# Loading the FFN weights: DRAM staging removed, SBUF placement and views of the weight tensor reworked

A Trainium2 kernel in raw Bass, reviewed for correctness before it was run.

## The reference

~~~python
import numpy as np
import jax
import jax.numpy as jnp
def _softmax(x, axis=-1):
    return jax.nn.softmax(x, axis=axis)
def _gelu(x):
    return jax.nn.gelu(x, approximate=True)
def _silu(x):
    return jax.nn.silu(x)
def _sigmoid(x):
    return jax.nn.sigmoid(x)
def _layernorm(x, axis=-1, eps=1e-05):
    m = jnp.mean(x, axis=axis, keepdims=True)
    v = jnp.var(x, axis=axis, keepdims=True)
    return (x - m) / jnp.sqrt(v + eps)
def _scatter_add(tgt, idx, src, axis=0):
    return tgt.at[idx].add(src)
def _segment_sum(src, seg, n):
    return jax.ops.segment_sum(src, seg, n)
kernel_name = 'mk_xattn_ffn_d1_seqx_r4_77f853'
def setup_inputs(seed: int=0):
    np.random.seed(seed)
    _w = jnp.asarray
    def _rec_inputs():
        import jax
        import jax.numpy as jnp
        _rk = jax.random.key(seed)
        x = 7.22e-05 + 1 * jax.random.normal(jax.random.fold_in(_rk, 1), (8, 256, 256), jnp.float32)
        _lenS = 256 - jax.random.randint(jax.random.fold_in(_rk, 7), (8,), 0, max(1, 256 // 4) + 1, jnp.int32)
        _lenS2 = 256 - jax.random.randint(jax.random.fold_in(_rk, 8), (8,), 0, max(1, 256 // 4) + 1, jnp.int32)
        _ctx_1024P = jax.random.normal(jax.random.fold_in(_rk, 11), (8, 16, 256), jnp.float32)
        _ctx_1024c = jax.random.dirichlet(jax.random.fold_in(_rk, 511), 0.3 * jnp.ones((16,), jnp.float32), (8, 256))
        _ctx_1024t = jnp.einsum('bsk,bkd->bsd', _ctx_1024c, _ctx_1024P)
        _ctx_1024t = _ctx_1024t * jax.lax.rsqrt(jnp.mean(jnp.square(_ctx_1024t)) + 1e-12) * 0.953939
        ctx_1024 = 4.13588e-05 + 0.999923 * (_ctx_1024t + 0.3 * jax.random.normal(jax.random.fold_in(_rk, 611), (8, 256, 256), jnp.float32))
        _validS = jnp.arange(256)[None, :] < _lenS[:, None]
        _validS2 = jnp.arange(256)[None, :] < _lenS2[:, None]
        _causal = jnp.tril(jnp.ones((256, 256), dtype=bool))
        mask_BxS2_ik1 = jnp.where(jnp.broadcast_to(_validS2[:, :], (8, 256)), 1, 0).astype(jnp.int32)
        return (x, ctx_1024, mask_BxS2_ik1)
    x, ctx_1024, mask_BxS2_ik1 = _rec_inputs()
    def _L0_xattn_setup():
        import jax, jax.numpy as jnp
        import numpy as np
        import math
        B, T, EMB = (4, 512, 256)
        PAD_TAIL = 64
        key = jax.random.key(seed)
        kq, kk, kv = jax.random.split(key, 3)
        query = jax.random.normal(kq, (B, T, EMB), dtype=jnp.float32)
        k = jax.random.normal(kk, (B, T, EMB), dtype=jnp.float32)
        value = jax.random.normal(kv, (B, T, EMB), dtype=jnp.float32)
        attention_mask = jnp.concatenate([jnp.ones((B, T - PAD_TAIL), dtype=jnp.int32), jnp.zeros((B, PAD_TAIL), dtype=jnp.int32)], axis=1)
        return {'query': query, 'key': k, 'value': value, 'attention_mask': attention_mask}
    _L0_xattn_all = _L0_xattn_setup()
    _L0_xattn_in = {k: v for k, v in _L0_xattn_all.items() if k in ()}
    del _L0_xattn_all
    def _L0_ffn_setup():
        import jax, jax.numpy as jnp
        import numpy as np
        D_IN, D_HID = (256, 1024)
        def _ternary(key, shape):
            return jax.random.randint(key, shape, -1, 2).astype(jnp.float32)
        def _tlin(x, w, s):
            return jnp.einsum('bsi,oi->bso', x, w) * s
        key = jax.random.key(seed)
        ks = jax.random.split(key, 12)
        inv = lambda fan: 1.0 / np.sqrt(fan).astype(np.float32)
        return {'x': jax.random.normal(ks[0], (4, 512, D_IN), dtype=jnp.float32), 'w1_w': _ternary(ks[1], (D_HID, D_IN)), 'w1_s': jax.random.uniform(ks[2], (D_HID,), dtype=jnp.float32) * inv(D_IN), 'w2_w': _ternary(ks[3], (D_HID, D_IN)), 'w2_s': jax.random.uniform(ks[4], (D_HID,), dtype=jnp.float32) * inv(D_IN), 'h1_w': _ternary(ks[5], (D_HID, D_HID)), 'h1_s': jax.random.uniform(ks[6], (D_HID,), dtype=jnp.float32) * inv(D_HID), 'h2_w': _ternary(ks[7], (D_HID, D_HID)), 'h2_s': jax.random.uniform(ks[8], (D_HID,), dtype=jnp.float32) * inv(D_HID), 'w3_w': _ternary(ks[9], (D_IN, D_HID)), 'w3_s': jax.random.uniform(ks[10], (D_IN,), dtype=jnp.float32) * inv(D_HID)}
    _L0_ffn_all = _L0_ffn_setup()
    _L0_ffn_in = {k: v for k, v in _L0_ffn_all.items() if k in ('w1_w', 'w1_s', 'w2_w', 'w2_s', 'h1_w', 'h1_s', 'h2_w', 'h2_s', 'w3_w', 'w3_s')}
    del _L0_ffn_all
    return {'x': x, 'ctx_1024': ctx_1024, 'mask_BxS2_ik1': mask_BxS2_ik1, 'L0_ffn_w1_w': _L0_ffn_in['w1_w'], 'L0_ffn_w1_s': _L0_ffn_in['w1_s'], 'L0_ffn_w2_w': _L0_ffn_in['w2_w'], 'L0_ffn_w2_s': _L0_ffn_in['w2_s'], 'L0_ffn_h1_w': _L0_ffn_in['h1_w'], 'L0_ffn_h1_s': _L0_ffn_in['h1_s'], 'L0_ffn_h2_w': _L0_ffn_in['h2_w'], 'L0_ffn_h2_s': _L0_ffn_in['h2_s'], 'L0_ffn_w3_w': _L0_ffn_in['w3_w'], 'L0_ffn_w3_s': _L0_ffn_in['w3_s']}
def reference(x, ctx_1024, mask_BxS2_ik1, L0_ffn_w1_w, L0_ffn_w1_s, L0_ffn_w2_w, L0_ffn_w2_s, L0_ffn_h1_w, L0_ffn_h1_s, L0_ffn_h2_w, L0_ffn_h2_s, L0_ffn_w3_w, L0_ffn_w3_s):
    import jax
    import jax.numpy as jnp
    def _L0_xattn_ref(query, key, value, attention_mask):
        import jax, jax.numpy as jnp
        import numpy as np
        import math
        B, T, EMB = (4, 512, 256)
        PAD_TAIL = 64
        Bq, Tq, emb = query.shape
        Tk = key.shape[1]
        scale = 1.0 / math.sqrt(emb)
        scores = jnp.einsum('bqd,bkd->bqk', query, key) * scale
        neg_inf = jnp.float32(-jnp.inf)
        if Tq == Tk:
            causal = jnp.triu(jnp.ones((Tq, Tk), dtype=bool), k=1)
            scores = jnp.where(causal[None, :, :], neg_inf, scores)
        key_pad = (attention_mask == 0)[:, None, :]
        scores = jnp.where(key_pad, neg_inf, scores)
        attn = jax.nn.softmax(scores, axis=-1)
        out = jnp.einsum('bqk,bkd->bqd', attn, value)
        return out
    def _L0_ffn_ref(x, w1_w, w1_s, w2_w, w2_s, h1_w, h1_s, h2_w, h2_s, w3_w, w3_s):
        import jax, jax.numpy as jnp
        import numpy as np
        D_IN, D_HID = (256, 1024)
        def _ternary(key, shape):
            return jax.random.randint(key, shape, -1, 2).astype(jnp.float32)
        def _tlin(x, w, s):
            return jnp.einsum('bsi,oi->bso', x, w) * s
        h = jax.nn.silu(_tlin(x, w1_w, w1_s)) * _tlin(x, w2_w, w2_s)
        h = jax.nn.gelu(_tlin(h, h1_w, h1_s), approximate=False)
        h = jax.nn.gelu(_tlin(h, h2_w, h2_s), approximate=False)
        return _tlin(h, w3_w, w3_s)
    x = x + _L0_xattn_ref(_layernorm(x, axis=-1), ctx_1024, ctx_1024, mask_BxS2_ik1)
    x = x + _L0_ffn_ref(_layernorm(x, axis=-1), L0_ffn_w1_w, L0_ffn_w1_s, L0_ffn_w2_w, L0_ffn_w2_s, L0_ffn_h1_w, L0_ffn_h1_s, L0_ffn_h2_w, L0_ffn_h2_s, L0_ffn_w3_w, L0_ffn_w3_s)
    return x
_drawn_inputs = setup_inputs
def setup_inputs(seed=0):
    import zlib
    import numpy as np
    out = dict(_drawn_inputs(seed))
    spreads = {}
    factors = {}
    for name, (base, spread) in spreads.items():
        noise = np.random.default_rng([zlib.crc32(name.encode()), seed]).standard_normal(out[name].shape)
        drawn = base * np.exp(spread * noise) if base else spread * noise
        out[name] = jnp.asarray(drawn.astype(out[name].dtype))
    for name, factor in factors.items():
        out[name] = (out[name] * factor).astype(out[name].dtype)
    return out
~~~

## The kernel before

This version passed the check below.

~~~python
from contextlib import ExitStack
import concourse.bass as bass
from concourse import mybir
F32 = mybir.dt.float32
F32R = mybir.dt.float32r
BF16 = mybir.dt.bfloat16
I32 = mybir.dt.int32
U16 = mybir.dt.uint16
ALU = mybir.AluOpType
ACT = mybir.ActivationFunctionType
RADD = bass.bass_isa.ReduceOp.add
P = 128
BATCH, SEQ, EMB, HID = 8, 256, 256, 1024
PAIR = 2
TOK = PAIR * SEQ
TILES = BATCH // PAIR
ROWS = TOK // P
EC = EMB // P
HC = HID // P
KEYS = P + SEQ
EPS = 1e-5
SCALE = float(EMB) ** -0.5
MASKED = -1.5e38
FLOOR = -1.0e37
PIECE = 1024
GU_P = 2 * EC * HID // PIECE
H_P = HC * HID // PIECE
DOWN_P = HC * EMB // PIECE
PIECES = GU_P + 2 * H_P + DOWN_P
GATE_UP_A, GATE_UP_B, HID1A, HID1B, HID1C, HID2A, HID2B, HID2C, DOWN = range(9)
HID1_CHUNKS = {HID1A: (0, 3), HID1B: (3, 5), HID1C: (5, 8)}
HID2_CHUNKS = {HID2A: (0, 3), HID2B: (3, 5), HID2C: (5, 8)}
SPANS = {GATE_UP_A: (0, GU_P // 2), GATE_UP_B: (GU_P // 2, GU_P), DOWN: (PIECES - DOWN_P, PIECES)}
SPANS.update({seg: (GU_P + a, GU_P + b) for seg, (a, b) in HID1_CHUNKS.items()})
SPANS.update({seg: (GU_P + H_P + a, GU_P + H_P + b) for seg, (a, b) in HID2_CHUNKS.items()})
RING = 6
CH = 3 * HC
def xattn_ffn(nc, x, ctx_rows_d, ctx_cols_d, mask_d, weights_d, scales_d, down_scale_d, out):
    staged_d = nc.dram_tensor("weights_staged", [PIECES, P, PIECE], F32).ap()
    x_v = x.rearrange("(t r p) d -> t p r d", p=P, r=ROWS)
    ctx_v = ctx_rows_d.rearrange("(t r p) d -> t p r d", p=P, r=ROWS)
    out_v = out.rearrange("(t r p) d -> t p r d", p=P, r=ROWS)
    stack = ExitStack()
    with stack:
        def sb(name, shape, dt=F32):
            return stack.enter_context(nc.sbuf_tensor(name, shape, dt))
        def sem(name):
            return stack.enter_context(nc.semaphore(name))
        weights = sb("weights", [P, PIECES, PIECE], F32R)
        h_hi = [sb(f"h_hi{n}", [P, HC, TOK], F32R) for n in range(2)]
        h_lo = [sb(f"h_lo{n}", [P, HC, TOK], F32R) for n in range(2)]
        xn_hi = sb("xn_hi", [P, EC, TOK], F32R)
        xn_lo = sb("xn_lo", [P, EC, TOK], F32R)
        x_in = sb("x_in", [P, ROWS, EMB])
        x_attn = sb("x_attn", [P, ROWS, EMB])
        residual = sb("residual", [P, ROWS, EMB])
        ctx_rows = sb("ctx_rows", [P, ROWS, EMB])
        ctx_cols = sb("ctx_cols", [P, EC, TOK])
        mask = sb("mask", [P, PAIR, KEYS])
        work = sb("work", [P, ROWS * EMB])
        turned = sb("turned", [P, EC * TOK])
        gate = sb("gate", [P, 2, TOK])
        act32 = sb("act32", [P, 3, TOK])
        down_scale = sb("down_scale", [P, EMB])
        scales = sb("scales", [P, 4, HC])
        ident = sb("ident", [P, P])
        tri = sb("tri", [P, P])
        scaled = sb("scaled", [P, 2, EMB])
        low_sums = sb("low_sums", [P, PIECES])
        seg_flags = sb("seg_flags", [P, len(SPANS)])
        stats = sb("stats", [P, ROWS, 6])
        mean_var = sb("mean_var", [P, ROWS, 2])
        var_eps = sb("var_eps", [P, ROWS])
        rstd = sb("rstd", [P, ROWS])
        minus_half = sb("minus_half", [P, ROWS])
        row_max = sb("row_max", [P, ROWS])
        neg_max = sb("neg_max", [P, ROWS])
        row_sum = sb("row_sum", [P, ROWS])
        zero_col = sb("zero_col", [P, 1])
        table_out = sb("table_out", [P, 2])
        inv_sum = sb("inv_sum", [P, ROWS])
        xn = work[:].rearrange("p (r d) -> p r d", r=ROWS)
        probs = work[:, 0:PAIR * KEYS].rearrange("p (b k) -> p b k", b=PAIR)
        q_cols = turned[:].rearrange("p (b c t) -> p b c t", b=PAIR, c=EC)
        test_out = scaled[:].rearrange("p n d -> p (n d)").bitcast(BF16)
        probs_t = turned[:, 0:PAIR * KEYS].rearrange("p (b k) -> p b k", b=PAIR)
        gate_scale, up_scale, h1_scale, h2_scale = (scales[:, n] for n in range(4))
        att = [stack.enter_context(nc.psum_tensor(f"att{n}", [P, 512], F32)) for n in range(2)]
        ring = [stack.enter_context(nc.psum_tensor(f"ring{n}", [P, 512], F32)) for n in range(RING)]
        staged = [sem(f"staged{n}") for n in range(PIECES)]
        loaded = [sem(f"loaded{n}") for n in range(PIECES)]
        scales_in = sem("scales_in")
        down_scale_in = sem("down_scale_in")
        x_loaded = [sem(f"x_loaded{b}") for b in range(PAIR)]
        ctx_cols_in = sem("ctx_cols_in")
        ctx_rows_in = sem("ctx_rows_in")
        mask_loaded = sem("mask_loaded")
        out_stored = sem("out_stored")
        ident_made = sem("ident_made")
        idle_made = sem("idle_made")
        tri_made = sem("tri_made")
        pool_step = sem("pool_step")
        rstd_ready = sem("rstd_ready")
        flag_ready = sem("flag_ready")
        low_summed = sem("low_summed")
        q_evacuated = sem("q_evacuated")
        probs_ready = sem("probs_ready")
        xn_hi_ready = sem("xn_hi_ready")
        residual_set = sem("residual_set")
        gate_done = sem("gate_done")
        hi_done = sem("hi_done")
        gelu_done = sem("gelu_done")
        stats_step = sem("stats_step")
        moments = sem("moments")
        xn_ready = sem("xn_ready")
        maxed = sem("maxed")
        mask_step = sem("mask_step")
        mask_made = sem("mask_made")
        neg_ready = sem("neg_ready")
        inv_ready = sem("inv_ready")
        probs_evac = [sem(f"probs_evac{b}") for b in range(PAIR)]
        x_attn_done = sem("x_attn_done")
        xn_split = sem("xn_split")
        gated = sem("gated")
        hi_made = sem("hi_made")
        split = sem("split")
        down_free = sem("down_free")
        result_done = sem("result_done")
        q_turned = sem("q_turned")
        scores_done = sem("scores_done")
        probs_turned = sem("probs_turned")
        attended = sem("attended")
        xn_turned = sem("xn_turned")
        gate_mm = sem("gate_mm")
        up_mm = sem("up_mm")
        hid_mm = sem("hid_mm")
        down_mm = sem("down_mm")
        def key_cols(q):
            return slice(0, P) if q == 0 else slice(P, KEYS)
        block = stack.enter_context(nc.Block())
        @block.sync
        def _(sp):
            def load_queries(t):
                for b in range(PAIR):
                    rows = slice(2 * b, 2 * b + 2)
                    sp.dma_start(x_in[:, rows], x_v[t][:, rows]).then_inc(x_loaded[b], 16)
            def load_keys(t):
                sp.dma_start(ctx_cols[:], ctx_cols_d[t]).then_inc(ctx_cols_in, 16)
            def load_mask(t):
                sp.dma_start(mask[:].bitcast(I32), mask_d[t].partition_broadcast(P)).then_inc(mask_loaded, 16)
            def load_values(t):
                sp.dma_start(ctx_rows[:], ctx_v[t]).then_inc(ctx_rows_in, 16)
            def load_next(t):
                sp.wait_ge(x_attn_done, ROWS * t)
                load_queries(t)
                load_keys(t)
                load_mask(t)
                load_values(t)
            def stage(n):
                sp.dma_start(staged_d[n], weights_d[n]).then_inc(staged[n], 16)
            def load_piece(n):
                sp.wait_ge(staged[n], 16)
                sp.dma_start(weights[:, n].bitcast(F32), staged_d[n]).then_inc(loaded[n], 16)
            def store(t):
                for r in range(ROWS):
                    sp.wait_ge(result_done, ROWS * t + r + 1)
                    sp.dma_start(out_v[t][:, r], residual[:, r]).then_inc(out_stored, 16)
            load_queries(0)
            load_keys(0)
            load_mask(0)
            stage(0)
            stage(1)
            load_values(0)
            load_piece(0)
            sp.dma_start(scales[:], scales_d).then_inc(scales_in, 16)
            load_piece(1)
            ahead = 2
            for n in range(2, 2 + ahead):
                stage(n)
            for n in range(2, PIECES):
                load_piece(n)
                if n + ahead < PIECES:
                    stage(n + ahead)
                if n == SPANS[HID1A][0]:
                    sp.dma_start(down_scale[:], down_scale_d.partition_broadcast(P)).then_inc(down_scale_in, 16)
                if n == SPANS[HID1B][0]:
                    sp.wait_ge(x_attn_done, ROWS)
                    load_queries(1)
                if n == SPANS[HID1C][1] - 1:
                    load_keys(1)
                    load_mask(1)
                    load_values(1)
            with sp.Fori(0, TILES - 2) as t:
                load_next(t + 2)
                store(t)
            for t in range(TILES - 2, TILES):
                store(t)
            sp.wait_ge(out_stored, 16 * ROWS * TILES)
        @block.gpsimd
        def _(pool):
            steps = [0]
            def chain(ins):
                ins.then_inc(pool_step, 1)
                steps[0] += 1
                pool.wait_ge(pool_step, steps[0])
            chain(nc.gpsimd.memset(ident[:], 0.0))
            nc.gpsimd.affine_select(out=ident[:], in_=ident[:], compare_op=ALU.not_equal, fill=1.0, base=0,
                                    pattern=[[-1, P]], channel_multiplier=1).then_inc(ident_made, 1)
            nc.gpsimd.memset(minus_half[:], -0.5).then_inc(ident_made, 1)
            chain(nc.gpsimd.memset(tri[:], 0.0))
            nc.gpsimd.affine_select(out=tri[:], in_=tri[:], compare_op=ALU.is_ge, fill=MASKED, base=0,
                                    pattern=[[-1, P]], channel_multiplier=1).then_inc(tri_made, 1)
            pool.wait_ge(ident_made, 2)
            def make_rstd(t, norm, rows=range(ROWS)):
                pool.wait_ge(moments, ROWS * (2 * t + norm) + rows[-1] + 1)
                cols = slice(rows[0], rows[-1] + 1)
                chain(nc.gpsimd.tensor_scalar(var_eps[:, cols], mean_var[:, cols, 1], 1.0, EPS, ALU.mult, ALU.add))
                nc.gpsimd.tensor_tensor(rstd[:, cols], var_eps[:, cols], minus_half[:, cols], op=ALU.pow
                                        ).then_inc(rstd_ready, len(rows))
            def combine_flag(seg):
                first, end = SPANS[seg]
                pool.wait_ge(low_summed, end)
                while end - first > 1:
                    h = (end - first) // 2
                    chain(nc.gpsimd.tensor_tensor(low_sums[:, first:first + h], low_sums[:, first:first + h],
                                                  low_sums[:, end - h:end], op=ALU.add))
                    end -= h
                nc.gpsimd.partition_all_reduce(seg_flags[:, seg:seg + 1], low_sums[:, first:first + 1], P, RADD
                                               ).then_inc(flag_ready, 1)
            make_rstd(0, 0, range(0, 2))
            make_rstd(0, 0, range(2, ROWS))
            make_rstd(0, 1, range(0, 2))
            combine_flag(GATE_UP_A)
            make_rstd(0, 1, range(2, ROWS))
            combine_flag(GATE_UP_B)
            combine_flag(HID1A)
            combine_flag(HID1B)
            make_rstd(1, 0)
            for seg in (HID1C, HID2A, HID2B, HID2C):
                combine_flag(seg)
            make_rstd(1, 1)
            combine_flag(DOWN)
            for t in range(2, TILES):
                make_rstd(t, 0)
                make_rstd(t, 1)
        @block.scalar
        def _(act):
            def test_piece(n):
                act.wait_ge(loaded[n], 16)
                if n:
                    act.wait_ge(low_summed, n)
                low = weights[:, n].bitcast(U16)[:, 0:2 * PIECE:2]
                nc.scalar.activation(test_out, low, ACT.Copy, accum_out=low_sums[:, n:n + 1]
                                     ).then_inc(low_summed, 1)
            def evacuate_q(t):
                for b in range(PAIR):
                    act.wait_ge(q_turned, PAIR * t + b + 1)
                    nc.scalar.activation(turned[:, b * 512:(b + 1) * 512], att[b][:], ACT.Copy, scale=SCALE
                                         ).then_inc(q_evacuated, 1)
            def exponentials(t):
                for n in range(ROWS):
                    b, cols = n // 2, key_cols(n % 2)
                    if n % 2 == 0:
                        act.wait_ge(neg_ready, PAIR * t + b + 1)
                    nc.scalar.activation(probs[:, b, cols], probs[:, b, cols], ACT.Exp, bias=neg_max[:, n:n + 1],
                                         accum_out=row_sum[:, n:n + 1]).then_inc(probs_ready, 1)
            def split_xn(t):
                for b in range(PAIR):
                    act.wait_ge(xn_turned, PAIR * t + b + 1)
                    nc.scalar.activation(xn_hi[:, :, b * SEQ:(b + 1) * SEQ],
                                         att[b][:].rearrange("p (c t) -> p c t", c=EC), ACT.Copy
                                         ).then_inc(xn_hi_ready, 1)
            def set_residual(t):
                act.wait_ge(x_attn_done, ROWS * (t + 1))
                if not isinstance(t, int) or t > 0:
                    act.wait_ge(out_stored, 16 * ROWS * t)
                nc.scalar.activation(residual[:], x_attn[:], ACT.Copy).then_inc(residual_set, 1)
            def hi_part(t, c):
                act.wait_ge(gated, HC * t + c + 1)
                nc.scalar.activation(h_hi[0][:, c], act32[:, c % 3], ACT.Copy).then_inc(hi_done, 1)
            def first_layer(t, tests=()):
                for c in range(HC + 1):
                    if c < HC:
                        act.wait_ge(gate_mm, HC * t + c + 1)
                        if c >= 2 or not isinstance(t, int) or t > 0:
                            act.wait_ge(gated, HC * t + c - 1)
                        nc.scalar.activation(gate[:, c % 2], ring[2 * c % RING][:], ACT.Silu,
                                             scale=gate_scale[:, c:c + 1]).then_inc(gate_done, 1)
                    if c >= 1:
                        hi_part(t, c - 1)
                    if c in (0, 2, 4) and tests:
                        test_piece(tests.pop(0))
            def gelu(t, layer, c):
                n = HC * (layer + 1) + c
                scale = (h1_scale, h2_scale)[layer]
                act.wait_ge(hid_mm, 2 * HC * t + HC * layer + c + 1)
                act.wait_ge(split, CH * t + n - 2)
                nc.scalar.activation(act32[:, n % 3], ring[(2 * HC + HC * layer + c) % RING][:], ACT.Gelu,
                                     scale=scale[:, c:c + 1]).then_inc(gelu_done, 1)
            def tile(t, tests=None, more=True):
                tests = tests or {}
                first_layer(t, tests.get("first layer", []))
                for layer in range(2):
                    for c in range(HC):
                        gelu(t, layer, c)
                        if (layer, c) == (0, 1):
                            set_residual(t)
                        for n in tests.get((layer, c), []):
                            test_piece(n)
                        if more and (layer, c) == (0, HID1_CHUNKS[HID1B][1] - 1):
                            evacuate_q(t + 1)
                        if more and (layer, c) == (0, HC - 1):
                            exponentials(t + 1)
                if more:
                    split_xn(t + 1)
                    load_table(1, ACT.Silu)
            def load_table(n, function):
                nc.scalar.activation(table_out[:, n:n + 1], zero_col[:], function)
            act.wait_ge(down_free, ROWS)
            load_table(0, ACT.Exp)
            evacuate_q(0)
            exponentials(0)
            act.wait_ge(probs_turned, PAIR)
            nc.scalar.activation(probs_t[:, 1], att[1][:, 0:KEYS], ACT.Copy).then_inc(probs_evac[1], 1)
            load_table(1, ACT.Silu)
            for n in range(*SPANS[GATE_UP_A]):
                test_piece(n)
            split_xn(0)
            for n in range(*SPANS[GATE_UP_B]):
                test_piece(n)
            act.wait_ge(scales_in, 16)
            tests = {"first layer": list(range(*SPANS[HID1A]))}
            after = ((0, 0), (0, 0), (0, 1), (0, 1), (0, 2), (0, 4), (0, 5), (0, 6),
                     (1, 0), (1, 1), (1, 2), (1, 3), (1, 3), (1, 5), (1, 6))
            for n, at in zip(range(SPANS[HID1B][0], PIECES), after, strict=True):
                tests.setdefault(at, []).append(n)
            tile(0, tests)
            with act.Fori(1, TILES - 1) as t:
                tile(t)
            tile(TILES - 1, more=False)
        @block.vector
        def _(dve):
            def norm_stats(r, src):
                nc.vector.bn_stats(out=stats[:, r], in_=src[:, r]).then_inc(stats_step, 1)
            def wait_stats(t, norm, r):
                dve.wait_ge(stats_step, ROWS * (2 * t + norm) + r + 1)
            def norm_moments(r):
                nc.vector.bn_aggr(out=mean_var[:, r], in_=stats[:, r]).then_inc(moments, 1)
            def normalise(t, norm, src, r):
                if r % 2 == 0:
                    dve.wait_ge(moments, ROWS * (2 * t + norm) + r + 2)
                    dve.wait_ge(rstd_ready, ROWS * (2 * t + norm) + (r + 2 if isinstance(t, int) and t == 0 else ROWS))
                nc.vector.tensor_scalar(xn[:, r], src[:, r], mean_var[:, r, 0:1], rstd[:, r:r + 1],
                                        ALU.subtract, ALU.mult).then_inc(xn_ready, 1)
            def make_mask(t):
                dve.wait_ge(mask_loaded, 16 * (t + 1))
                nc.vector.tensor_scalar(mask[:], mask[:].bitcast(I32), 0.0, MASKED, ALU.is_equal, ALU.mult
                                        ).then_inc(mask_step, 1)
                dve.wait_ge(mask_step, t + 1)
                for b in range(PAIR):
                    for at in (0, KEYS - P):
                        ins = nc.vector.tensor_tensor(mask[:, b, at:at + P], mask[:, b, at:at + P], tri[:],
                                                      op=ALU.add)
                ins.then_inc(mask_made, 1)
            def wait_scores(t):
                dve.wait_ge(mask_made, t + 1)
                dve.wait_ge(scores_done, PAIR * (t + 1))
            def mask_and_max(t, b):
                for n in (2 * b, 2 * b + 1):
                    cols = key_cols(n % 2)
                    nc.vector.tensor_tensor_reduce(out=probs[:, b, cols], in0=att[b][:, cols], in1=mask[:, b, cols],
                                                   scale=1.0, scalar=FLOOR, op0=ALU.add, op1=ALU.max,
                                                   accum_out=row_max[:, n:n + 1]).then_inc(maxed, 1)
                dve.wait_ge(maxed, ROWS * t + 2 * b + 2)
                nc.vector.tensor_scalar(neg_max[:, 2 * b:2 * b + 2], row_max[:, 2 * b:2 * b + 2], -1.0, None, ALU.mult
                                        ).then_inc(neg_ready, 1)
            def evacuate_probs(t, b):
                dve.wait_ge(probs_turned, PAIR * t + b + 1)
                nc.vector.tensor_copy(probs_t[:, b], att[b][:, 0:KEYS]).then_inc(probs_evac[b], 1)
            def add_attention(t, b):
                if b == 0:
                    dve.wait_ge(probs_ready, ROWS * (t + 1))
                    nc.vector.reciprocal(inv_sum[:], row_sum[:]).then_inc(inv_ready, 1)
                    dve.wait_ge(inv_ready, t + 1)
                if b == 0 and (not isinstance(t, int) or t > 0):
                    dve.wait_ge(residual_set, t)
                dve.wait_ge(attended, PAIR * t + b + 1)
                for r in (2 * b, 2 * b + 1):
                    nc.vector.scalar_tensor_tensor(out=x_attn[:, r], in0=att[b][:, (r % 2) * EMB:][:, 0:EMB],
                                                   scalar=inv_sum[:, r:r + 1], in1=x_in[:, r],
                                                   op0=ALU.mult, op1=ALU.add).then_inc(x_attn_done, 1)
            def stats_after_attention(t, b):
                for r in (2 * b, 2 * b + 1):
                    dve.wait_ge(x_attn_done, ROWS * t + r + 1)
                    norm_stats(r, x_attn)
            def moments_after_attention(t, b):
                for r in (2 * b, 2 * b + 1):
                    wait_stats(t, 1, r)
                    norm_moments(r)
            def split_xn(t, b):
                toks = slice(b * SEQ, (b + 1) * SEQ)
                dve.wait_ge(xn_hi_ready, PAIR * t + b + 1)
                nc.vector.tensor_tensor(xn_lo[:, :, toks], att[b][:].rearrange("p (c t) -> p c t", c=EC),
                                        xn_hi[:, :, toks].bitcast(F32), op=ALU.subtract).then_inc(xn_split, 1)
            def lo_part(t, n, buf, c):
                nc.vector.tensor_tensor(h_lo[buf][:, c], act32[:, n % 3], h_hi[buf][:, c].bitcast(F32),
                                        op=ALU.subtract).then_inc(split, 1)
            def first_layer(t):
                for c in range(HC + 1):
                    if c < HC:
                        dve.wait_ge(up_mm, HC * t + c + 1)
                        dve.wait_ge(gate_done, HC * t + c + 1)
                        if not isinstance(t, int) or CH * t + c - 2 > 0:
                            dve.wait_ge(split, CH * t + c - 2)
                        nc.vector.scalar_tensor_tensor(out=act32[:, c % 3], in0=ring[(2 * c + 1) % RING][:],
                                                       scalar=up_scale[:, c:c + 1], in1=gate[:, c % 2],
                                                       op0=ALU.mult, op1=ALU.mult).then_inc(gated, 1)
                    if c >= 1:
                        dve.wait_ge(hi_done, HC * t + c)
                        lo_part(t, c - 1, 0, c - 1)
            def split_hidden(t, layer, c):
                n = HC * (layer + 1) + c
                buf = (layer + 1) % 2
                dve.wait_ge(gelu_done, 2 * HC * t + HC * layer + c + 1)
                nc.vector.tensor_copy(h_hi[buf][:, c], act32[:, n % 3]).then_inc(hi_made, 1)
                dve.wait_ge(hi_made, 2 * HC * t + HC * layer + c + 1)
                lo_part(t, n, buf, c)
            def results(t):
                dve.wait_ge(down_scale_in, 16)
                dve.wait_ge(residual_set, t + 1)
                for r in range(ROWS):
                    bank = ring[(4 * HC + r) % RING]
                    dve.wait_ge(down_mm, ROWS * t + r + 1)
                    if r >= 2:
                        dve.wait_ge(result_done, ROWS * t + r - 1)
                    nc.vector.tensor_tensor(scaled[:, r % 2], bank[:, 0:EMB], down_scale[:], op=ALU.mult
                                            ).then_inc(down_free, 1)
                    dve.wait_ge(down_free, ROWS * (t + 1) + r + 1)
                    nc.vector.tensor_tensor(residual[:, r], residual[:, r], scaled[:, r % 2], op=ALU.add
                                            ).then_inc(result_done, 1)
            def tile(t, more=True):
                first_layer(t)
                for layer in range(2):
                    for c in range(HC):
                        at = (layer, c) if more else None
                        if at == (0, 1):
                            wait_stats(t + 1, 0, ROWS - 1)
                        if at == (0, HC - 1):
                            wait_scores(t + 1)
                        if at == (1, HID2_CHUNKS[HID2C][0]):
                            wait_stats(t + 1, 1, ROWS - 1)
                        split_hidden(t, layer, c)
                        if at == (0, 0):
                            for r in range(ROWS):
                                if r % 2 == 0:
                                    dve.wait_ge(x_loaded[r // 2], 16 * (t + 2))
                                norm_stats(r, x_in)
                        if at in ((0, 1), (1, HID2_CHUNKS[HID2C][0])):
                            for r in range(ROWS):
                                norm_moments(r)
                        if at == (0, 2):
                            for r in range(ROWS):
                                normalise(t + 1, 0, x_in, r)
                        if at == (0, 4):
                            make_mask(t + 1)
                        if at == (0, HC - 1):
                            for b in range(PAIR):
                                mask_and_max(t + 1, b)
                        if at == (1, HID2_CHUNKS[HID2A][1] - 1):
                            for b in range(PAIR):
                                evacuate_probs(t + 1, b)
                        if at == (1, HID2_CHUNKS[HID2B][1] - 1):
                            for b in range(PAIR):
                                add_attention(t + 1, b)
                                stats_after_attention(t + 1, b)
                        if at == (1, HID2_CHUNKS[HID2C][0] + 1):
                            for r in range(ROWS):
                                normalise(t + 1, 1, x_attn, r)
                if more:
                    for b in range(PAIR):
                        split_xn(t + 1, b)
                results(t)
            nc.vector.memset(zero_col[:], 0.0).then_inc(down_free, ROWS)
            nc.vector.memset(h_lo[0][:, 0].bitcast(F32), 0.0).then_inc(idle_made, 1)
            for b in range(PAIR):
                dve.wait_ge(x_loaded[b], 16)
                for r in (2 * b, 2 * b + 1):
                    norm_stats(r, x_in)
                for r in (2 * b, 2 * b + 1):
                    wait_stats(0, 0, r)
                    norm_moments(r)
            for r in range(ROWS):
                normalise(0, 0, x_in, r)
            dve.wait_ge(tri_made, 1)
            make_mask(0)
            dve.wait_ge(mask_made, 1)
            for b in range(PAIR):
                dve.wait_ge(scores_done, b + 1)
                mask_and_max(0, b)
            evacuate_probs(0, 0)
            for b in range(PAIR):
                add_attention(0, b)
                stats_after_attention(0, b)
                moments_after_attention(0, b)
            for r in range(ROWS):
                normalise(0, 1, x_attn, r)
            for b in range(PAIR):
                split_xn(0, b)
            dve.wait_ge(scales_in, 16)
            tile(0)
            with dve.Fori(1, TILES - 1) as t:
                tile(t)
            tile(TILES - 1, more=False)
        @block.tensor
        def _(pe):
            def turn_rows(t, norm, done):
                for b in range(PAIR):
                    for r in (2 * b, 2 * b + 1):
                        pe.wait_ge(xn_ready, ROWS * (2 * t + norm) + r + 1)
                        for c in range(EC):
                            at = c * SEQ + r % 2 * P
                            ins = nc.tensor.transpose(att[b][:, at:at + P], xn[:, r, c * P:(c + 1) * P], ident[:])
                    ins.then_inc(done, 1)
            def scores(t):
                pe.wait_ge(ctx_cols_in, 16 * (t + 1))
                for b in range(PAIR):
                    pe.wait_ge(q_evacuated, PAIR * t + b + 1)
                    for q in range(2):
                        cols = key_cols(q)
                        for c in range(EC):
                            ins = nc.tensor.matmul(att[b][:, cols], q_cols[:, b, c, q * P:(q + 1) * P],
                                                   ctx_cols[:, c, b * SEQ:b * SEQ + (q + 1) * P],
                                                   start=(c == 0), stop=(c == EC - 1))
                    ins.then_inc(scores_done, 1)
            def turn_probs(t, b):
                pe.wait_ge(probs_ready, ROWS * t + 2 * b + 2)
                for n in range(KEYS // P):
                    ins = nc.tensor.transpose(att[b][:, n * P:(n + 1) * P], probs[:, b, n * P:(n + 1) * P],
                                              ident[:])
                ins.then_inc(probs_turned, 1)
            def attend(t, b):
                if b == 0:
                    pe.wait_ge(ctx_rows_in, 16 * (t + 1))
                pe.wait_ge(probs_evac[b], t + 1)
                for q in range(2):
                    for k in range(q + 1):
                        n = k + q
                        ins = nc.tensor.matmul(att[b][:, q * EMB:(q + 1) * EMB],
                                               probs_t[:, b, n * P:(n + 1) * P], ctx_rows[:, 2 * b + k],
                                               start=(k == 0), stop=(k == q))
                ins.then_inc(attended, 1)
            def gate_and_up(t, chunks, dt):
                ahead = [c for c in chunks if c < RING // 2]
                order = [(c, b, slice(b * SEQ, (b + 1) * SEQ)) for b in range(PAIR) for c in ahead]
                order += [(c, None, slice(0, TOK)) for c in chunks if c not in ahead]
                for c, b, toks in order:
                    if c == 0:
                        pe.wait_ge(xn_split, PAIR * t + b + 1)
                    elif c in ahead and b == 0:
                        pe.wait_ge(down_free, ROWS * t + 2 * c)
                    elif b is None:
                        pe.wait_ge(gated, HC * t + c - 2)
                    for which, done in ((0, gate_mm), (1, up_mm)):
                        bank = ring[(2 * c + which) % RING]
                        for k in range(EC):
                            at = ((c % 2 * 2 + which) * EC + k) * P
                            w = weights[:, c // 2, at:at + P].bitcast(dt)
                            for part in (xn_hi, xn_lo):
                                ins = nc.tensor.matmul(bank[:, toks], w, part[:, k, toks].bitcast(dt),
                                                       start=(k == 0 and part is xn_hi),
                                                       stop=(k == EC - 1 and part is xn_lo))
                        if toks.stop == TOK:
                            ins.then_inc(done, 1)
            def hidden(t, layer, chunks, dt):
                src = layer % 2
                for c in chunks:
                    if c == 0 and layer == 0:
                        pe.wait_ge(gated, HC * t + HC - 2)
                    elif c == 0:
                        pe.wait_ge(gelu_done, 2 * HC * t + HC - RING + 1)
                    elif c >= RING:
                        pe.wait_ge(gelu_done, 2 * HC * t + HC * layer + c - RING + 1)
                    bank = ring[(2 * HC + HC * layer + c) % RING]
                    for k in range(HC):
                        if c == 0:
                            pe.wait_ge(split, CH * t + HC * layer + k + 1)
                        w = weights[:, GU_P + H_P * layer + c, k * P:(k + 1) * P].bitcast(dt)
                        for part in (h_hi[src], h_lo[src]):
                            ins = nc.tensor.matmul(bank[:], w, part[:, k].bitcast(dt),
                                                   start=(k == 0 and part is h_hi[src]),
                                                   stop=(k == HC - 1 and part is h_lo[src]))
                    ins.then_inc(hid_mm, 1)
            def down(t, dt):
                last = HC - 1
                for r, chunks in ((0, range(last)), (1, range(last)), (0, (last,)), (1, (last,)),
                                  (2, range(HC)), (3, range(HC))):
                    bank = ring[(4 * HC + r) % RING]
                    if r < 2 and chunks[0] == 0:
                        pe.wait_ge(gelu_done, 2 * HC * t + 2 * HC - RING + 1 + r)
                    for k in chunks:
                        if r == 0:
                            pe.wait_ge(split, CH * t + 2 * HC + k + 1)
                        n, at = divmod(k * EMB, PIECE)
                        w = weights[:, GU_P + 2 * H_P + n, at:at + EMB].bitcast(dt)
                        for part in (h_hi[0], h_lo[0]):
                            ins = nc.tensor.matmul(bank[:, 0:EMB], part[:, k, r * P:(r + 1) * P].bitcast(dt), w,
                                                   start=(k == 0 and part is h_hi[0]),
                                                   stop=(k == last and part is h_lo[0]))
                    if chunks[-1] == last:
                        ins.then_inc(down_mm, 1)
            def segment(seg, products):
                pe.wait_ge(flag_ready, seg + 1)
                flag = pe.value_load(seg_flags[0:1, seg:seg + 1].bitcast(I32), min_val=0, max_val=2**31 - 1)
                with pe.If(flag == 0):
                    products(F32R)
                with pe.Else():
                    products(F32)
            def tile(t, more=True):
                def hidden_segment(seg, layer, span):
                    segment(seg, lambda dt: hidden(t, layer, range(*span), dt))
                segment(GATE_UP_A, lambda dt: gate_and_up(t, range(HC // 2), dt))
                segment(GATE_UP_B, lambda dt: gate_and_up(t, range(HC // 2, HC), dt))
                hidden_segment(HID1A, 0, HID1_CHUNKS[HID1A])
                hidden_segment(HID1B, 0, HID1_CHUNKS[HID1B])
                if more:
                    turn_rows(t + 1, 0, q_turned)
                hidden_segment(HID1C, 0, HID1_CHUNKS[HID1C])
                if more:
                    scores(t + 1)
                hidden_segment(HID2A, 1, HID2_CHUNKS[HID2A])
                if more:
                    for b in range(PAIR):
                        turn_probs(t + 1, b)
                hidden_segment(HID2B, 1, HID2_CHUNKS[HID2B])
                if more:
                    for b in range(PAIR):
                        attend(t + 1, b)
                hidden_segment(HID2C, 1, HID2_CHUNKS[HID2C])
                if more:
                    turn_rows(t + 1, 1, xn_turned)
                segment(DOWN, lambda dt: down(t, dt))
            def stay_busy(n):
                for _ in range(n):
                    nc.tensor.matmul(ring[RING - 1][:], h_lo[0][:, 0, 0:P], h_lo[0][:, 0], start=True, stop=True)
            pe.wait_ge(idle_made, 1)
            stay_busy(10)
            pe.wait_ge(ident_made, 2)
            turn_rows(0, 0, q_turned)
            scores(0)
            stay_busy(2)
            turn_probs(0, 0)
            stay_busy(1)
            turn_probs(0, 1)
            for b in range(PAIR):
                attend(0, b)
            stay_busy(13)
            turn_rows(0, 1, xn_turned)
            stay_busy(2)
            with pe.Fori(0, TILES - 1) as t:
                tile(t)
            tile(TILES - 1, more=False)
def kernel(**inputs):
    import numpy as np
    import concourse.bacc as bacc
    from concourse.bass_utils import run_bass_kernel_spmd
    def chunked(w, chunks):
        w = np.asarray(w)
        return w.reshape(chunks, -1, w.shape[1] // P, P).transpose(0, 3, 2, 1)
    x = np.asarray(inputs["x"]).reshape(BATCH * SEQ, EMB)
    ctx = np.asarray(inputs["ctx_1024"])
    key_mask = np.asarray(inputs["mask_BxS2_ik1"])
    gate_up = np.stack([chunked(inputs["L0_ffn_w1_w"], HC), chunked(inputs["L0_ffn_w2_w"], HC)], axis=2)
    gate_up = gate_up.reshape(GU_P, 2, P, PIECE // 2).transpose(0, 2, 1, 3).reshape(GU_P, P, PIECE)
    hidden = [chunked(inputs[f"L0_ffn_h{n}_w"], HC).reshape(H_P, P, PIECE) for n in (1, 2)]
    down = chunked(inputs["L0_ffn_w3_w"], 1).reshape(P, DOWN_P, PIECE).transpose(1, 0, 2)
    scales = np.stack([np.asarray(inputs[f"L0_ffn_{n}_s"]).reshape(HC, P).T for n in ("w1", "w2", "h1", "h2")], axis=1)
    arrays = {
        "in_x": x,
        "in_ctx_rows": ctx.reshape(BATCH * SEQ, EMB),
        "in_ctx_cols": ctx.reshape(TILES, TOK, EC, P).transpose(0, 3, 2, 1),
        "in_mask": np.concatenate([key_mask[:, 0:P], key_mask], axis=1).reshape(TILES, PAIR * KEYS),
        "in_weights": np.concatenate([gate_up, *hidden, down]),
        "in_scales": scales,
        "in_down_scale": np.asarray(inputs["L0_ffn_w3_s"]),
    }
    arrays = {k: np.ascontiguousarray(a) for k, a in arrays.items()}
    nc = bacc.Bacc("TRN2", target_bir_lowering=False, num_devices=1)
    args = [nc.dram_tensor(k, a.shape, mybir.dt.from_np(a.dtype), kind="ExternalInput").ap() for k, a in arrays.items()]
    out = nc.dram_tensor("out_dram", (BATCH * SEQ, EMB), F32, kind="ExternalOutput").ap()
    xattn_ffn(nc, *args, out)
    results = run_bass_kernel_spmd(nc, [arrays], core_ids=[0])
    return results.results[0]["out_dram"].reshape(BATCH, SEQ, EMB)
~~~

## The change

The kernel used to copy every weight piece to an internal DRAM tensor and then load it into SBUF, which moved each of the 22 pieces twice and put a semaphore wait between the two moves. This version loads each piece straight from the input. It places the weights at the top of SBUF under two names at one offset: `weights_in` in float32 for the DMA and the low-half test, and `weights` in float32r for the matmuls. An assert checks that the ordinary allocations leave that region free.

~~~diff
--- before.py
+++ after.py
@@ -35,9 +35,8 @@
 SPANS.update({seg: (GU_P + H_P + a, GU_P + H_P + b) for seg, (a, b) in HID2_CHUNKS.items()})
 RING = 6
 CH = 3 * HC
 def xattn_ffn(nc, x, ctx_rows_d, ctx_cols_d, mask_d, weights_d, scales_d, down_scale_d, out):
-    staged_d = nc.dram_tensor("weights_staged", [PIECES, P, PIECE], F32).ap()
     x_v = x.rearrange("(t r p) d -> t p r d", p=P, r=ROWS)
     ctx_v = ctx_rows_d.rearrange("(t r p) d -> t p r d", p=P, r=ROWS)
     out_v = out.rearrange("(t r p) d -> t p r d", p=P, r=ROWS)
     stack = ExitStack()
@@ -45,9 +44,13 @@
         def sb(name, shape, dt=F32):
             return stack.enter_context(nc.sbuf_tensor(name, shape, dt))
         def sem(name):
             return stack.enter_context(nc.semaphore(name))
-        weights = sb("weights", [P, PIECES, PIECE], F32R)
+        bytes_of_weights = 4 * PIECES * PIECE
+        weights_at = nc.sbuf_top - bytes_of_weights
+        weights_at -= weights_at % 64
+        weights_in = nc.alloc_sbuf_tensor_at("weights_in", [P, PIECES, PIECE], F32, offset=weights_at)
+        weights = nc.alloc_sbuf_tensor_at("weights", [P, PIECES, PIECE], F32R, offset=weights_at)
         h_hi = [sb(f"h_hi{n}", [P, HC, TOK], F32R) for n in range(2)]
         h_lo = [sb(f"h_lo{n}", [P, HC, TOK], F32R) for n in range(2)]
         xn_hi = sb("xn_hi", [P, EC, TOK], F32R)
         xn_lo = sb("xn_lo", [P, EC, TOK], F32R)
@@ -86,9 +89,8 @@
         probs_t = turned[:, 0:PAIR * KEYS].rearrange("p (b k) -> p b k", b=PAIR)
         gate_scale, up_scale, h1_scale, h2_scale = (scales[:, n] for n in range(4))
         att = [stack.enter_context(nc.psum_tensor(f"att{n}", [P, 512], F32)) for n in range(2)]
         ring = [stack.enter_context(nc.psum_tensor(f"ring{n}", [P, 512], F32)) for n in range(RING)]
-        staged = [sem(f"staged{n}") for n in range(PIECES)]
         loaded = [sem(f"loaded{n}") for n in range(PIECES)]
         scales_in = sem("scales_in")
         down_scale_in = sem("down_scale_in")
         x_loaded = [sem(f"x_loaded{b}") for b in range(PAIR)]
@@ -136,8 +138,9 @@
         hid_mm = sem("hid_mm")
         down_mm = sem("down_mm")
         def key_cols(q):
             return slice(0, P) if q == 0 else slice(P, KEYS)
+        assert nc.sbuf_bytes_remaining >= bytes_of_weights + 64
         block = stack.enter_context(nc.Block())
         @block.sync
         def _(sp):
             def load_queries(t):
@@ -155,33 +158,23 @@
                 load_queries(t)
                 load_keys(t)
                 load_mask(t)
                 load_values(t)
-            def stage(n):
-                sp.dma_start(staged_d[n], weights_d[n]).then_inc(staged[n], 16)
             def load_piece(n):
-                sp.wait_ge(staged[n], 16)
-                sp.dma_start(weights[:, n].bitcast(F32), staged_d[n]).then_inc(loaded[n], 16)
+                sp.dma_start(weights_in[:, n], weights_d[n]).then_inc(loaded[n], 16)
             def store(t):
                 for r in range(ROWS):
                     sp.wait_ge(result_done, ROWS * t + r + 1)
                     sp.dma_start(out_v[t][:, r], residual[:, r]).then_inc(out_stored, 16)
             load_queries(0)
             load_keys(0)
             load_mask(0)
-            stage(0)
-            stage(1)
             load_values(0)
             load_piece(0)
+            load_piece(1)
             sp.dma_start(scales[:], scales_d).then_inc(scales_in, 16)
-            load_piece(1)
-            ahead = 2
-            for n in range(2, 2 + ahead):
-                stage(n)
             for n in range(2, PIECES):
                 load_piece(n)
-                if n + ahead < PIECES:
-                    stage(n + ahead)
                 if n == SPANS[HID1A][0]:
                     sp.dma_start(down_scale[:], down_scale_d.partition_broadcast(P)).then_inc(down_scale_in, 16)
                 if n == SPANS[HID1B][0]:
                     sp.wait_ge(x_attn_done, ROWS)
@@ -248,9 +241,9 @@
             def test_piece(n):
                 act.wait_ge(loaded[n], 16)
                 if n:
                     act.wait_ge(low_summed, n)
-                low = weights[:, n].bitcast(U16)[:, 0:2 * PIECE:2]
+                low = weights_in[:, n].bitcast(U16)[:, 0:2 * PIECE:2]
                 nc.scalar.activation(test_out, low, ACT.Copy, accum_out=low_sums[:, n:n + 1]
                                      ).then_inc(low_summed, 1)
             def evacuate_q(t):
                 for b in range(PAIR):
~~~

## The check

The check is the build for the chip, then a run in the instruction-level simulator with its race detector on. The run must end, and the outputs must be finite and agree with the reference within bounds. The ways it can end:

A. it passes
B. a data race: two accesses to the same memory (SBUF, PSUM or DRAM) that nothing orders, a PSUM bank conflict among them
C. a semaphore race: a wait that different increments can meet, or an increment or clear that is not ordered with a wait and can change what the wait sees
D. deadlock or hang: instructions wait on each other for ever, whether the build finds the cycle, the simulator stops, or the run times out
E. NaN or inf turns up in an output or on the way
F. wrong values: finite, but they differ from the reference by more than the check allows
G. a read of memory that was never written or still holds another tile's data, or an access out of bounds
H. the build refuses the kernel: no space, an operand or instruction that the hardware rules do not allow, or a check of the builder such as low-precision accumulation
I. the chip stops the program with an error

## The review, before the run

**Space.** PIECES is 4 + 16 + 2 = 22, so the weights take 22 * 4096 = 90112 bytes per partition.
- The hidden buffers take 65536 bytes and `xn_hi`/`xn_lo` 8192.
- The four row buffers take 16384, and `ctx_cols`, `work`, `turned` and `gate` another 16384.
- `mask` is 3072, `act32` 6144, `scaled` 2048 and `down_scale` 1024. The rest is under 2 KB.
- The total without weights is about 120.5 KB (decimal). The Trainium skill's SBUF page gives about 208 KiB usable, 212992 bytes.

About 92.5 KB therefore remains against the asserted 90112 + 64 = 90176, a margin of roughly 2.3 KB before padding. The earlier version fitted the same total.

The assert holds only if `alloc_sbuf_tensor_at` does not itself reduce `nc.sbuf_bytes_remaining`. If it did, about 2.4 KB would remain and the build would stop. The wording of the assert, which asks for the weights' bytes still to be free, fits an allocator that grows from the bottom and ignores fixed placements. The code shown cannot settle this.

**Aliasing.** `weights_in` and `weights` share `offset=weights_at`, shape and element size, so `[:, n]` names the same bytes in both. The offset is rounded down to 64, so alignment is sound. No ordinary tensor reaches the region if the assert holds.

**Order of weight writes and reads.** Each piece is written once and has its own semaphore.
- `act.wait_ge(loaded[n], 16)` orders the DMA before the test on the scalar engine.
- The test increments `low_summed`, and the pool engine waits `pool.wait_ge(low_summed, end)`.
- The pool engine then increments `flag_ready`, and the tensor engine waits `pe.wait_ge(flag_ready, seg + 1)` before any product of that segment.

This chain is unchanged and orders bytes whatever the tensor is called. A detector that works by address finds write before read. The read is also initialised, because the DMA has filled those addresses.

**Removed semaphores.** `staged` has no remaining waiter or increment. `loaded[n]` gets exactly 16, once.

**Sync queue.** The only wait left in the weight loop is `sp.wait_ge(x_attn_done, ROWS)` at n = 7. The first tile's attention needs no weight piece, so this cannot form a cycle. Piece 8 and the tile 1 queries follow it. The pool engine waits for piece 8 in HID1B and then for tile 1 moments, and both become available. `load_keys(1)`, `load_mask(1)` and `load_values(1)` come at n = 11, after that wait, when the first tile has finished with their buffers.

**DMA.** Each load is [128, 1024] float32 to float32 on the hardware queue, so there is no cast. It uses 4 KiB rows, far below the per-engine descriptor limit. More DMAs are in flight than before, but none shares a semaphore with another stream.

**Test pieces.** 22 - 7 = 15 pieces match the 15 entries of `after`. `weights_in[:, n].bitcast(U16)[:, 0:2 * PIECE:2]` still selects the low halves. `scaled` is written only after the DOWN flag, so `test_out` cannot collide with it.

**Numerics.** The same bytes reach the array. The exactness test still chooses between float32r and float32, so the result does not change.

**Least trust: the build's view of the two names.** `weights` has no writer under its own name, and float32r matmul operands read it. The earlier detour through internal DRAM suggests that the build objects to float32 input data feeding such a matmul. A check that looks up writers by tensor name finds none here and should have nothing to object to. A check by address would find the float32 DMA from an input, and one that demands a writer would refuse `weights`. The three allocator names carry a smaller risk of the same kind. No line of the code closes this, but overlapping tensors are a plausible use of a call that takes an explicit offset.

Chances: A 0.67, B 0.05, C 0.01, D 0.02, E 0.01, F 0.01, G 0.04, H 0.18, I 0.01.

Forecast: A

## The result

The version read memory that it had not written, or went out of bounds.

~~~text
RuntimeError: Attempt to read data for sbuf tensor weights_50 (id: 7) accessed memory that's potentially conflicting with
  - weights_in_49 (line 51, 
~~~

## The repair

A later version passed the same check. Against the failing version:

~~~diff
--- before.py
+++ after.py
@@ -36,6 +36,7 @@
 RING = 6
 CH = 3 * HC
 def xattn_ffn(nc, x, ctx_rows_d, ctx_cols_d, mask_d, weights_d, scales_d, down_scale_d, out):
+    staged_d = nc.dram_tensor("weights_staged", [PIECES, P, PIECE], F32).ap()
     x_v = x.rearrange("(t r p) d -> t p r d", p=P, r=ROWS)
     ctx_v = ctx_rows_d.rearrange("(t r p) d -> t p r d", p=P, r=ROWS)
     out_v = out.rearrange("(t r p) d -> t p r d", p=P, r=ROWS)
@@ -45,11 +46,7 @@
             return stack.enter_context(nc.sbuf_tensor(name, shape, dt))
         def sem(name):
             return stack.enter_context(nc.semaphore(name))
-        bytes_of_weights = 4 * PIECES * PIECE
-        weights_at = nc.sbuf_top - bytes_of_weights
-        weights_at -= weights_at % 64
-        weights_in = nc.alloc_sbuf_tensor_at("weights_in", [P, PIECES, PIECE], F32, offset=weights_at)
-        weights = nc.alloc_sbuf_tensor_at("weights", [P, PIECES, PIECE], F32R, offset=weights_at)
+        weights = sb("weights", [P, PIECES, PIECE], F32R)
         h_hi = [sb(f"h_hi{n}", [P, HC, TOK], F32R) for n in range(2)]
         h_lo = [sb(f"h_lo{n}", [P, HC, TOK], F32R) for n in range(2)]
         xn_hi = sb("xn_hi", [P, EC, TOK], F32R)
@@ -90,6 +87,7 @@
         gate_scale, up_scale, h1_scale, h2_scale = (scales[:, n] for n in range(4))
         att = [stack.enter_context(nc.psum_tensor(f"att{n}", [P, 512], F32)) for n in range(2)]
         ring = [stack.enter_context(nc.psum_tensor(f"ring{n}", [P, 512], F32)) for n in range(RING)]
+        staged = [sem(f"staged{n}") for n in range(PIECES)]
         loaded = [sem(f"loaded{n}") for n in range(PIECES)]
         scales_in = sem("scales_in")
         down_scale_in = sem("down_scale_in")
@@ -139,7 +137,6 @@
         down_mm = sem("down_mm")
         def key_cols(q):
             return slice(0, P) if q == 0 else slice(P, KEYS)
-        assert nc.sbuf_bytes_remaining >= bytes_of_weights + 64
         block = stack.enter_context(nc.Block())
         @block.sync
         def _(sp):
@@ -159,8 +156,11 @@
                 load_keys(t)
                 load_mask(t)
                 load_values(t)
+            def stage(n):
+                sp.dma_start(staged_d[n], weights_d[n]).then_inc(staged[n], 16)
             def load_piece(n):
-                sp.dma_start(weights_in[:, n], weights_d[n]).then_inc(loaded[n], 16)
+                sp.wait_ge(staged[n], 16)
+                sp.dma_start(weights[:, n].bitcast(F32), staged_d[n]).then_inc(loaded[n], 16)
             def store(t):
                 for r in range(ROWS):
                     sp.wait_ge(result_done, ROWS * t + r + 1)
@@ -168,12 +168,19 @@
             load_queries(0)
             load_keys(0)
             load_mask(0)
+            stage(0)
+            stage(1)
             load_values(0)
             load_piece(0)
+            sp.dma_start(scales[:], scales_d).then_inc(scales_in, 16)
             load_piece(1)
-            sp.dma_start(scales[:], scales_d).then_inc(scales_in, 16)
+            ahead = 2
+            for n in range(2, 2 + ahead):
+                stage(n)
             for n in range(2, PIECES):
                 load_piece(n)
+                if n + ahead < PIECES:
+                    stage(n + ahead)
                 if n == SPANS[HID1A][0]:
                     sp.dma_start(down_scale[:], down_scale_d.partition_broadcast(P)).then_inc(down_scale_in, 16)
                 if n == SPANS[HID1B][0]:
@@ -183,7 +190,7 @@
                     load_keys(1)
                     load_mask(1)
                     load_values(1)
-            with sp.Fori(0, TILES - 2) as t:
+            for t in range(TILES - 2):
                 load_next(t + 2)
                 store(t)
             for t in range(TILES - 2, TILES):
@@ -242,7 +249,7 @@
                 act.wait_ge(loaded[n], 16)
                 if n:
                     act.wait_ge(low_summed, n)
-                low = weights_in[:, n].bitcast(U16)[:, 0:2 * PIECE:2]
+                low = weights[:, n].bitcast(U16)[:, 0:2 * PIECE:2]
                 nc.scalar.activation(test_out, low, ACT.Copy, accum_out=low_sums[:, n:n + 1]
                                      ).then_inc(low_summed, 1)
             def evacuate_q(t):
@@ -328,7 +335,7 @@
             for n, at in zip(range(SPANS[HID1B][0], PIECES), after, strict=True):
                 tests.setdefault(at, []).append(n)
             tile(0, tests)
-            with act.Fori(1, TILES - 1) as t:
+            for t in range(1, TILES - 1):
                 tile(t)
             tile(TILES - 1, more=False)
         @block.vector
@@ -501,7 +508,7 @@
                 split_xn(0, b)
             dve.wait_ge(scales_in, 16)
             tile(0)
-            with dve.Fori(1, TILES - 1) as t:
+            for t in range(1, TILES - 1):
                 tile(t)
             tile(TILES - 1, more=False)
         @block.tensor
@@ -649,7 +656,7 @@
             stay_busy(13)
             turn_rows(0, 1, xn_turned)
             stay_busy(2)
-            with pe.Fori(0, TILES - 1) as t:
+            for t in range(TILES - 1):
                 tile(t)
             tile(TILES - 1, more=False)
 def kernel(**inputs):
~~~

## Which parts matter

Each of these was run through the same check:

- only the part of the repair at lines 39 to 39 (from `x_v = x.rearrange("(t r p) d -> t p r d", p=P, r=ROWS)`) of the failing version: read memory that it had not written, or went out of bounds, as before
- only the part of the repair at lines 245 to 331 (from `low = weights_in[:, n].bitcast(U16)[:, 0:2 * PIECE:2]`) of the failing version: read memory that it had not written, or went out of bounds, as before
- only the part of the repair at lines 504 to 652 (from `with dve.Fori(1, TILES - 1) as t:`) of the failing version: read memory that it had not written, or went out of bounds, as before
- the repair without its part at lines 171 to 186 (from `load_values(0)`) of the failing version: deadlocked ("DeadlockException: Deadlock detected! / simulate(): machine quiescent with 30 timeline(s) still parked — deadlock: /   core 0 I-1692: parked on DeviceAcquire { device: Engine { engine: PE, component: WAIT_STAGE }, role: OTHER, parts: DeviceParts { mask: 65535, mode: 0 } }")
- the repair without its part at lines 504 to 652 (from `with dve.Fori(1, TILES - 1) as t:`) of the failing version: passed the check

## Why

**The fault.** The change gives one SBUF region two owners. `weights_in = nc.alloc_sbuf_tensor_at("weights_in", ..., F32, offset=weights_at)` and `weights = nc.alloc_sbuf_tensor_at("weights", ..., F32R, offset=weights_at)` are separate allocations over the same 90112 bytes per partition.

All writes go through the first name: `sp.dma_start(weights_in[:, n], weights_d[n])`. The scalar engine's test also reads the first name. Only the matmuls use the second, and no instruction writes through it.

**How the message comes about.** The DMA fills piece 0 as `weights_in`, and `test_piece` reads it under the same name, so nothing is raised there. Then `low_summed` and `flag_ready` open the first segment.

The first read of `weights` in code order is in `gate_and_up`. At t = 0, c = 0, which = 0, k = 0, `w = weights[:, c // 2, at:at + P].bitcast(dt)` selects piece 0, columns 0 to 127. The earlier `stay_busy` matmuls read only `h_lo`.

The tool refuses a read "for sbuf tensor weights_50" because the memory is "potentially conflicting with" `weights_in_49`. It gives line 51, which counts out to the `weights_in` allocation. So the simulator keeps account of bytes by tensor as well as by address. Here data written under `weights_in` did not count as the data of `weights`. Whether a write through `weights` would have satisfied the tool is not shown.

**What the repair does.** It removes both fixed placements and restores `weights = sb("weights", [P, PIECES, PIECE], F32R)`. The load writes `weights[:, n].bitcast(F32)` and the test reads `weights[:, n].bitcast(U16)`. The dtype now changes through a view of one allocation, so writer and readers share an owner.

This removes the condition that the checker refuses. The chain `loaded`, `low_summed`, `flag_ready` is the same in both versions, so no missing order is being covered up.

**What the runs of parts decide.**
- `staged_d` alone fails as before. It only declares a DRAM tensor.
- The part at lines 245 to 331 alone fails as before. It moves the test to `weights` and unrolls the scalar loop, while the DMA still writes `weights_in`. The scalar engine's test is then the first read of `weights` in the chain, though the message of that run is not printed.
- The unrolled vector and tensor loops alone fail as before, and the repair without them passes. They have nothing to do with the fault.
- The `sp` and `act` loops are not isolated. The version before the change passed with `Fori` on all four engines.
- The repair without its part at lines 171 to 186 deadlocks for a reason of its own. After `load_values(0)` the sync queue reaches `load_piece(0)`, which waits on `staged[0]`. Its only increment is in `stage`, which then has no caller. `loaded`, `low_summed` and `flag_ready` never rise, and the tensor engine waits behind them. That run stops before any weight is read, so it says nothing about the fault.

**What is not settled.** No run shows the single allocation alone. The staging copy does not bear on ownership of SBUF bytes, so a smaller repair to try would be one `weights` tensor with `sp.dma_start(weights[:, n].bitcast(F32), weights_d[n])` (not run). Whether the build accepts that direct load, or needs the detour through `staged_d`, is not shown. The message is cut off, so its list of conflicting tensors may be longer.

## On a chip

As far as the code shows, only the checker objects: both names have the same offset, and the `loaded`, `low_summed`, `flag_ready` chain orders each DMA before the matmul that reads it. The Trainium skill's "SBUF — State Buffer" page describes an operand as a start address with step and count pairs, so the chip has no tensor name to compare. No run on a chip is shown.

## The review in hindsight

The review went wrong at the end of its paragraph on the order of weight writes and reads: "The read is also initialised, because the DMA has filled those addresses." What it said there about order is not contradicted by the run. That last sentence assumed without checking that the simulator accounts for memory by address alone. A read of memory that holds another tensor's data is itself one way to fail the check, and that risk got 0.04.

The review did name the right place as least trusted and noted that "`weights` has no writer under its own name". It then put that risk on the build, within the 0.18 for H, and closed with "overlapping tensors are a plausible use of a call that takes an explicit offset", after granting that no line of the code closes the question.

The code offered a contrast. Wherever the passing version used the same bytes in another dtype, it took a `.bitcast` of one allocation, as in `mask[:].bitcast(I32)` and `weights[:, n].bitcast(F32)`. Two allocations over the same bytes were new here. The findings on space, semaphores and the sync queue were not contradicted by the run.

## What to carry to other kernels

When a change places two tensors at one offset, list the writers and readers of each name separately. Here the simulator refused a read through a name that was never written, although the addresses were filled through the other name and the semaphores ordered the accesses. To see the same bytes in another dtype, take a `.bitcast` view of a single allocation, which passed here. Correct order between accesses does not settle who owns the bytes.
